# Windowed self-attention, causal cross-attention, then a capacity-limited top-2 mixture of experts

A Trainium2 kernel in raw Bass, and a series of changes to it. Each change is traced through the code, then its result is given.

PLAN is one sorted list of named segments, and each engine walks it in that order, running its own handlers and meeting the others through semaphores. Sixteen attention units, windowed "s" and causal "c", compute scores by query into the two nat banks, where the vector engine takes negated row maxima, and scores by key into the two byk banks, which feed the exponentials and PV. Other matrix products rotate through three work banks, whose turn numbers in WORK_TURN are matched by work_full and work_free. Pool builds the masks once, signals masks_ready, and later scatters routed tokens to DRAM and adds expert outputs back. Sixteen expert passes follow, overlapping the last units, and a final normalisation is stored per batch.

## The inputs

The reference program's inputs, by name, type and shape:

~~~text
x: float32 [8, 256, 256]
ctx_1024: float32 [8, 256, 256]
L0_attn_Wqkv: float32 [768, 256]
L0_attn_bqkv: float32 [768]
L0_attn_Wo: float32 [256, 256]
L0_attn_bo: float32 [256]
L0_xattn_Wq: float32 [256, 256]
L0_xattn_bq: float32 [256]
L0_xattn_Wk: float32 [256, 256]
L0_xattn_bk: float32 [256]
L0_xattn_Wv: float32 [256, 256]
L0_xattn_bv: float32 [256]
L0_xattn_gamma: float32 [256]
L0_xattn_beta: float32 [256]
L0_ffn_w_router: float32 [256, 8]
L0_ffn_wi: float32 [8, 256, 1024]
L0_ffn_wo: float32 [8, 1024, 256]
~~~

## The kernel

This version passes the check below. Parts that the changes do not touch are left out, as marked.

~~~python
from contextlib import ExitStack
import concourse.bass as bass
from concourse import mybir
F32 = mybir.dt.float32
BF16 = mybir.dt.bfloat16
U32 = mybir.dt.uint32
ALU = mybir.AluOpType
ACT = mybir.ActivationFunctionType
AX = mybir.AxisListType.X
P = 128
B, T, D = 8, 256, 256
H, HD, WIN = 16, 16, 64
C = D // P
HC = H // C
QT = T // P
NT = B * QT
G = H // 4
Q_SLOTS = (0, 1, 0, 1, 2, 0)
K_SLOTS = (0, 0, 1, 1, 0, 2)
SIDE = len(Q_SLOTS) * 16
KR = 6 * HD
MR = 3
KEYS0 = {"s": 192, "c": 256}
JOBS = 3 * G
E, TOPK, CAP, F = 8, 2, 160, 1024
GROUPS = 2
GB = B // GROUPS
GT = NT // GROUPS
FC = F // P
REST = CAP - P
ZW = 2 * D // 8
NG = E * TOPK * GT
ROW = D + 4
TOKENS = NT * P
NO_TOKEN = 1e9
ID, GATE, ID4 = D, D + 1, D + 2
BAD = 4096.0
NEG = -3.0e38
EPS = 1e-5
UNITS = [("s", 0), ("s", 1), ("s", 2), ("s", 3), ("c", 0), ("s", 4), ("c", 1), ("s", 5), ("c", 2), ("s", 6), ("c", 3), ("s", 7),
         ("c", 4), ("c", 5), ("c", 6), ("c", 7)]
UNIT_OF = {u: k for k, u in enumerate(UNITS)}
PAIRS = 4
TOK = 3
X1S = 4
WSLOTS = 4
XES = 5
X_SLOT = (0, 1, 2, 3, 0, 1, 2, 0)
X_TURN = (1, 1, 1, 1, 2, 2, 2, 3)
X_BEFORE = {4: 0, 5: 1, 6: 2, 7: 4}
LOADS = ((-20, 0), (-17.3, 1), (-16, 2), (-5, 3), (-4, 4), (2, 5), (6, 6), (14, 7), (22, 8), (26, 9))
CLOSING = {
    14: ((198.8, "FQ"), (200.0, "R1"), (200.25, "L1"), (201.1, "R2"), (201.3, "L2"), (202.1, "XS"), (202.5, "XR"), (203.5, "RT")),
    15: ((207.1, "FQ"), (207.9, "R1"), (208.2, "L1"), (208.8, "R2"), (209.0, "L2"), (210.5, "XS"), (210.6, "XR"), (211.4, "RT")),
}
PASSES = [(e, 0) for e in range(E)] + [(e, 1) for e in reversed(range(E))]
def t_slot(k, j):
    last = len(UNITS) - 1
    if k == last:
        return 199.6 + 0.6 * j
    if k == last - 1 and j >= 6:
        return 194 + 0.6 * (j - 6)
    return first_slot(k) + 18 + j
def first_slot(k):
    return JOBS * k + (2 if k >= 4 else 0)
def in_order():
    plan = []
    def add(slot, name, k, n=0):
        plan.append((slot, len(plan), name, k, n))
    last = len(UNITS) - 1
    for k, (layer, b) in enumerate(UNITS):
        n0 = first_slot(k)
        if layer == "s":
            for later, earlier in X_BEFORE.items():
                if earlier == b:
                    add(n0 + 9.6, "LX", UNIT_OF["s", later])
            if b == 3:
                add(n0 + 9.7, "LC", UNIT_OF["c", 2])
            for at, name in ((-19, "QS"), (-18, "SQ"), (-17.5, "KS"), (-16.5, "SK"), (8.5, "VS"), (20, "XB"),
                             (34, "Y2"), (35, "WO"), (36, "R3"), (36.8, "L3")):
                add(n0 + at, name, k)
        else:
            if b + TOK < B:
                add(n0 + 11.1, "LC", UNIT_OF["c", b + TOK])
            late = 2 if b == B - 1 else 0
            for at, name in ((-19, "KC"), (-18, "CK"), (late - 11.5, "XC"), (late - 10.2, "QC"), (late - 9.2, "SC"), (late - 6, "XA"), (10, "VC")):
                add(n0 + at, name, k)
            for at, name in CLOSING.get(k, ((n0 + 33.3, "FQ"), (n0 + 34.4, "R1"), (n0 + 35.2, "L1"), (n0 + 37, "R2"), (n0 + 37.7, "L2"),
                                            (n0 + 39.4, "XS"), (n0 + 39.5, "XR"), (n0 + 40.9, "RT"))):
                add(at, name, k)
        for j in range(JOBS):
            add(n0 + j, "N", k, j)
            add(t_slot(k, j), "T", k, j)
        add(n0 + 12, "MP", k)
        add(n0 + 14 if k < last else 195.6, "MT", k)
        for g in range(G):
            add(n0 + 22.2 + 3 * g if k < last - 1 else t_slot(k, 3 * g + 2) + (1.1 if g < G - 1 else 0.5), "PV", k, g)
        add(n0 + 32.6 if k < last - 1 else (198.6, 206.9)[k - last + 1], "YA", k)
        add(n0 + 32.9 if k < last - 1 else (198.7, 207.0)[k - last + 1], "YB", k)
    for at, i in LOADS:
        add(at, "LD", i)
    end = first_slot(UNIT_OF["c", GB - 1]) + 41
    for at, name in ((end, "GA"), (end + 1, "GP"), (end + 2, "GC"), (end + 3, "GD")):
        add(at, name, 0)
    for at, name in ((211.5, "GA"), (212.6, "GP"), (212.8, "GC"), (213.0, "GD")):
        add(at, name, 1)
    for i in range(TOPK * GT):
        add(end + 3.1 + 0.75 * i, "GS", 0, i)
        add(213.1 + 0.6 * i, "GS", 1, i)
    begin = [194.9, 201.2, 207.5, 213.4]
    while len(begin) < len(PASSES) + 1:
        begin.append(begin[-1] + 5.4)
    h_slots = {0: (194.9, 195.9, 197.2), 1: (201.2, 203.0, 204.8), 2: (208.4, 209.6, 210.4)}
    e_slots = {0: (199.0, 199.2, 199.5), 1: (207.3, 208.6, 209.2), 2: (212.2, 213.2, 216.2), 3: (begin[4] + 0.8, begin[4] + 0.81, 222.3)}
    t_slots = {0: 194.0, 1: 198.9, 2: 207.2, 3: 211.0}
    l_slots = {0: 184.5, 1: 185.5, 2: 196.9, 3: 200.0, 4: 204.9, 5: 209.3, 6: 216.3, 7: 222.4}
    for x in range(len(PASSES)):
        t = begin[x]
        for name, at in zip(("H0", "H1", "H2"), h_slots.get(x, (t, t + 2, t + 3.2))):
            add(at, name, x)
        add(t_slots.get(x, begin[x - 1] + 2.6), "XT", x)
        add(l_slots.get(x, begin[x - 3] + 1.9), "EL", x)
        t = begin[x + 1]
        for name, at in zip(("EY", "EV", "ES"), e_slots.get(x, (t + 0.8, t + 0.81, t + 1.5))):
            add(at, name, x)
    for i in range(WSLOTS):
        add(first_slot(12 + i) + 30.5 if i < 2 else (197.3, 206.5)[i - 2], "WL", i)
        add(200.3 if i == 0 else begin[i + 1] + 1, "WL", i + WSLOTS)
        add(begin[E + i + 1] + 1, "WL", E + i)
    for c in range(GB):
        add(begin[E] + 4.2 + 0.1 * c, "FL", 0, c)
        for at, name in ((2.6, "FM"), (2.8, "FR"), (4.5, "FF"), (4.6, "FN"), (4.9, "FS")):
            add(begin[E + 1 + c] + at, name, 0, c)
        add(begin[-1] + 1.6 + 0.01 * c, "FL", 1, c)
        for at, name in ((0, "FM"), (0.1, "FR"), (1.3, "FF"), (1.4, "FN"), (1.5, "FS")):
            add(begin[-1] + 2 + c + at, name, 1, c)
    return [seg[2:] for seg in sorted(plan)]
PLAN = in_order()
WORK_SEGS = ("QS", "KS", "VS", "KC", "XC", "QC", "VC", "FQ", "XR", "RT", "MT", "YA", "YB", "Y2", "WO", "GP", "XT", "H0", "H1", "H2", "EY")
WB = 3
WORK_TURN = {seg[0:2]: (i % WB, i // WB) for i, seg in enumerate(seg for seg in PLAN if seg[0] in WORK_SEGS)}
def weights_of(i):
    e = i if i < E else 2 * WSLOTS + 3 - i
    return e, e % WSLOTS
def weight_turn(e, n):
    return 1 if e < WSLOTS and n == 0 else 2 if e >= WSLOTS else 3
def attention_and_experts(nc: bass.Bass, a, out):
    with ExitStack() as ctx:
        def sb(name, shape, dt=F32):
            return ctx.enter_context(nc.sbuf_tensor(name, shape, dt))
        def sem(name):
            return ctx.enter_context(nc.semaphore(name))
        def sems(name, n):
            return [sem(f"{name}{i}") for i in range(n)]
        work = [ctx.enter_context(nc.psum_tensor(f"work{i}", [P, 512], F32)) for i in range(WB)]
        nat = [ctx.enter_context(nc.psum_tensor(f"nat{i}", [P, 512], F32)) for i in range(2)]
        byk = [ctx.enter_context(nc.psum_tensor(f"byk{i}", [P, 512], F32)) for i in range(2)]
        pv = ctx.enter_context(nc.psum_tensor("pv", [P, 512], F32))
        ident = sb("ident", [P, P])
        identb = sb("identb", [P, P], BF16)
        causal_q = sb("causal_q", [P, 1, P], BF16)
        window_q = sb("window_q", [P, 1, P], BF16)
        window_q1 = sb("window_q1", [P, 1, 192], BF16)
        causal_k = sb("causal_k", [P, 1, P], BF16)
        window_k0 = sb("window_k0", [P, 1, 192], BF16)
        window_k1 = sb("window_k1", [P, 1, P], BF16)
        mq0 = {"s": window_q, "c": causal_q}
        mq1 = {"s": window_q1, "c": causal_q}
        mk0 = {"s": window_k0, "c": causal_k}
        mk1 = {"s": window_k1, "c": causal_k}
        ws = sb("ws", [P, C, 3 * D])
        woT = sb("woT", [P, C, D])
        wc = {n: sb(f"w{n}_c", [P, C, D]) for n in "qkv"}
        bias = sb("bias", [P, 4 * C])
        rows = sb("rows", [P, 5, D])
        bv = {"s": rows[:, 0, :], "c": rows[:, 1, :]}
        bo, gamma, beta = (rows[:, i, :] for i in (2, 3, 4))
# ... lines 178 to 187 left out
        PAIR_U = H * T
# ... lines 189 to 235 left out
        def flat(tile, names):
            return tile[tuple([slice(None)] * len(tile.shape))].rearrange(f"p {names} -> p ({names})")
# ... lines 238 to 252 left out
        x_dram = nc.dram_tensor("expert_x", [E * GROUPS * CAP, ROW], F32).ap()
        y_dram = nc.dram_tensor("token_y", [TOKENS + P + P // 4, D], F32).ap()
# ... lines 255 to 282 left out
        def wait(eng, semaphore, value):
            if value > 0:
                eng.wait_ge(semaphore, value)
        def computed(eng, name, k):
            b, n = WORK_TURN[name, k]
            eng.wait_ge(work_full[b], n + 1)
            return work[b]
        def emptied(eng, name, k):
            b, n = WORK_TURN[name, k]
            eng.wait_ge(work_free[b], n + 1)
        def released(name, k):
            return work_free[WORK_TURN[name, k][0]]
        def last_t(eng, k):
            eng.wait_ge(byk_full[(JOBS - 1) % 2], (JOBS * k + JOBS - 1) // 2 + 1)
        def walk(handlers):
            for name, k, n in PLAN:
                f = handlers.get(name)
                if f is not None:
                    layer, b = UNITS[k]
                    f(k, n, layer, b)
        def x_T(b):
            return xT[:, X_SLOT[b], :, :] if X_SLOT[b] < TOK else cT[:, TOK - 1, :, :]
        block = ctx.enter_context(nc.Block())
        @block.sync
        def _(sp):
# ... lines 308 to 310 left out
            def LX(k, n, layer, b):
                computed(sp, "VS", UNIT_OF["s", X_BEFORE[b]])
                sp.dma_start(x_T(b), a["x_T"][b]).then_inc(x_in[X_SLOT[b]], 16)
# ... lines 314 to 326 left out
            def side_q(k, n, layer, b):
                stack_side("q", k)
# ... lines 329 to 335 left out
            def MT(k, n, layer, b):
                emptied(sp, "MT", k)
                for i in range(MR):
                    sp.dma_start(stack["q", k % PAIRS][KR + i:KR + i + 1, :, :], mT[i * H:(i + 1) * H, k % 2, :])\
                        .then_inc(m_rows[k % 2], 16)
            def EL(x, _, layer, b):
# ... lines 342 to 345 left out
                if x % E == 0:
                    for k in range(TOPK):
                        for half in range(2):
                            sp.wait_ge(put_done[k][half], GT // 2 * 16 * (n + 1))
                if x == 3:
                    for k in (14, 15):
# ... lines 352 to 359 left out
            y_v = y_dram[0:TOKENS, :].rearrange("(t p) d -> p t d", p=P)
            def XS(k, n, layer, b):
                sp.wait_ge(x2_ready, b + 1)
                sp.dma_start(y_v[:, b * QT:(b + 1) * QT, :], xres[:, b * QT:(b + 1) * QT, 0:D]).then_inc(x2_stored, 16)
# ... lines 364 to 369 left out
            def FS(n, c, layer, _):
                b = n * GB + c
                sp.wait_ge(out_ready, b + 1)
                sp.dma_start(out_v[:, b * QT:(b + 1) * QT, :], xres[:, b * QT:(b + 1) * QT, 0:D]).then_inc(out_stored, 16)
# ... lines 374 to 376 left out
        def _(pe):
            def work_job(name, k, emit):
                b, n = WORK_TURN[name, k]
                wait(pe, work_free[b], n)
                emit(work[b]).then_inc(work_full[b], 1)
            def transposes(bank, srcs):
                for i, src in enumerate(srcs):
                    last = nc.tensor.transpose(bank[:, i * P:(i + 1) * P], src, ident[:, :])
                return last
            def by_feature(bank, w, m0, tokens):
                for m in range(C):
                    for c in range(C):
                        last = nc.tensor.matmul(bank[:, m * T:(m + 1) * T], w[:, c, m0 + m * P:m0 + (m + 1) * P], tokens[:, c, :],
                                                start=(c == 0), stop=(c == C - 1))
                return last
            def by_token(bank, w, n0, tokens):
                for t in range(QT):
                    for c in range(C):
# ... lines 395 to 397 left out
            def QS(k, n, layer, b):
                if b == 0:
                    pe.wait_ge(ws_in, 16)
                pe.wait_ge(x_in[X_SLOT[b]], 16 * X_TURN[b])
                work_job("QS", k, lambda bank: by_feature(bank, ws, 0, x_T(b)))
            def KS(k, n, layer, b):
                work_job("KS", k, lambda bank: by_feature(bank, ws, D, x_T(b)))
            def VS(k, n, layer, b):
                if b == 0:
                    pe.wait_ge(w_s_v_in, 16)
                work_job("VS", k, lambda bank: by_token(bank, ws, 2 * D, x_T(b)))
            def KC(k, n, layer, b):
                if b == 0:
                    pe.wait_ge(wc_in["k"], 16)
                pe.wait_ge(c_in[b % TOK], 16 * (b // TOK + 1))
                work_job("KC", k, lambda bank: by_feature(bank, wc["k"], 0, cT[:, b % TOK, :, :]))
            def VC(k, n, layer, b):
                if b == 0:
                    pe.wait_ge(wc_in["v"], 16)
                work_job("VC", k, lambda bank: by_token(bank, wc["v"], 0, cT[:, b % TOK, :, :]))
            def XC(k, n, layer, b):
                pe.wait_ge(x1_ready, b + 1)
                work_job("XC", k, lambda bank: transposes(
                    bank, [x1[:, b % X1S, t, c * P:(c + 1) * P] for c in range(C) for t in range(QT)]))
            def QC(k, n, layer, b):
                if b == 0:
                    pe.wait_ge(wc_in["q"], 16)
                emptied(pe, "XC", k)
                work_job("QC", k, lambda bank: by_feature(bank, wc["q"], 0, x1_T))
            def bank_scores(bank, mask, heads, w, at, emit_pair):
                mw = mask.shape[2]
                nc.tensor.matmul(bank[:, 0:heads * w].rearrange("p (h t) -> p h t", t=w)[:, :, at:at + mw], identb[:, :],
                                 mask[:, :, :].broadcast_to([P, heads, mw]), start=True, stop=False, skip_group_check=True)
                for i in range(heads):
                    lhsT, rhs = emit_pair(i)
                    last = nc.tensor.matmul(bank[:, i * w:(i + 1) * w], lhsT, rhs, start=False, stop=(i == heads - 1), skip_group_check=True)
                return last
            def N(k, j, layer, b):
                q, ks = stack["q", k % PAIRS], stack["k", k % PAIRS]
                if j == 0:
                    if k == 0:
                        pe.wait_ge(masks_ready, 1)
                    pe.wait_ge(stacked["q"][k % PAIRS], SIDE * (k // PAIRS + 1))
                    pe.wait_ge(stacked["k"][k % PAIRS], SIDE * (k // PAIRS + 1))
                job = JOBS * k + j
                wait(pe, nat_free[job % 2], job // 2)
                g, i = divmod(j, 3)
                bank = nat[job % 2]
                if i == 0:
                    h0 = 4 * g
                    last = bank_scores(bank, mq0[layer], 4, P, 0, lambda h: (q[0:KR, h0 + h, 0:P], ks[0:KR, h0 + h, 0:P]))
                else:
                    h0, w = 4 * g + 2 * (i - 1), KEYS0[layer]
                    last = bank_scores(bank, mq1[layer], 2, w, w - mq1[layer].shape[2],
                                       lambda h: (q[0:KR, h0 + h, P:T], ks[0:KR, h0 + h, T - w:T]))
                last.then_inc(nat_full[job % 2], 1)
            def MT(k, n, layer, b):
                pe.wait_ge(mp_ready, k + 1)
                def emit(bank):
                    o = bank[:, :].bitcast(BF16)
                    for t in range(QT):
# ... lines 459 to 461 left out
            def T_(k, j, layer, b):
# ... lines 463 to 467 left out
                job = JOBS * k + j
                wait(pe, exp_ready, job - 1)
                g, i = divmod(j, 3)
                bank = byk[job % 2]
# ... lines 472 to 474 left out
                else:
                    h0 = 4 * g
                    last = bank_scores(bank, mk1[layer], 4, P, 0, lambda h: (ks[0:KR + MR, h0 + h, P:T], q[0:KR + MR, h0 + h, P:T]))
                last.then_inc(byk_full[job % 2], 1)
            def PV(k, g, layer, b):
                pe.wait_ge(exp_ready, JOBS * k + 3 * g + 3)
                if g == 0:
                    if layer == "s":
# ... lines 483 to 495 left out
            def Y1(name, t):
                def handle(k, n, layer, b):
                    pe.wait_ge(yT_ready, 2 * (k + 1))
                    work_job(name, k, lambda bank: transposes(bank, [yT[:, g, t * P:(t + 1) * P] for g in range(G)]))
                return handle
            def FQ(k, n, layer, b):
                work_job("FQ", k, lambda bank: transposes(
                    bank, [fq[:, b % X1S, c, t * P:(t + 1) * P] for t in range(QT) for c in range(C)]))
            def Y2(k, n, layer, b):
                pe.wait_ge(ynat_ready, b + 1)
                work_job("Y2", k, lambda bank: transposes(
                    bank, [ynat["s"][:, t, c * P:(c + 1) * P] for c in range(C) for t in range(QT)]))
            def WO(k, n, layer, b):
                if b == 0:
                    pe.wait_ge(w_s_o_in, 16)
                emptied(pe, "Y2", k)
                work_job("WO", k, lambda bank: by_token(bank, woT, 0, yn_T))
            def XR(k, n, layer, b):
                pe.wait_ge(x2_ready, b + 1)
                work_job("XR", k, lambda bank: transposes(
                    bank, [xres[:, b * QT + t, c * P:(c + 1) * P] for c in range(C) for t in range(QT)]))
            def RT(k, n, layer, b):
                if b == 0:
                    pe.wait_ge(wr_in, 16)
# ... lines 520 to 526 left out
                work_job("RT", k, emit)
            def GP(n, _, layer, b):
                pe.wait_ge(pool_consts, 1)
                pe.wait_ge(choice_ready, n + 1)
                def emit(bank):
                    nc.tensor.matmul(bank[:, 0:NG], tri[:, :], choice[:, n, :], start=True, stop=True)
                    return nc.tensor.matmul(bank[:, NG:2 * NG], onesb[:, :], choice[:, n, :], start=False, stop=True, skip_group_check=True)
# ... lines 534 to 557 left out
            def EY(x, _, layer, b):
                e, n = PASSES[x]
                pe.wait_ge(wo_in[e % WSLOTS], 16 * weight_turn(e, n))
                for name in ("H0", "H1", "H2"):
                    emptied(pe, name, x)
                def emit(bank):
                    for f in range(FC):
                        nc.tensor.matmul(bank[:, 0:D], hT[x % 2][:, f, 0:P], wo[e % WSLOTS][:, f, :], start=(f == 0), stop=(f == FC - 1))
                    for f in range(FC):
                        for j in range(4):
                            mm = nc.tensor.matmul(bank[32 * j:32 * j + REST, D:D + ZW], hT[x % 2][:, f, P:CAP],
                                                  wo[e % WSLOTS][:, f, j * ZW:(j + 1) * ZW], start=(f == 0), stop=(f == FC - 1),
                                                  skip_group_check=True)
                    return mm
                work_job("EY", x, emit)
# ... lines 573 to 577 left out
        def _(act):
            nc.scalar.preload_act_table_set("natural_log_exp_and_others")
            def two(bank):
                return bank[:, :].rearrange("p (a b) -> p a b", a=2)
            def biased(dst, name, k, first, func):
                bank = computed(act, name, k)
                for m in range(C):
                    last = nc.scalar.activation(dst[:, m, :], bank[:, m * T:(m + 1) * T], func, bias=bias[:, first + m:first + m + 1])
                return last
            def parts_free(side, k):
                if k >= 2:
                    act.wait_ge(stacked[side][(k - 2) % PAIRS], SIDE * ((k - 2) // PAIRS + 1))
            def QS(k, n, layer, b):
                if b == 0:
                    act.wait_ge(bias_in, 16)
                parts_free("q", k)
                biased(parts["q"][:, k % 2, 0, :, :], "QS", k, 0, ACT.Identity).then_inc(part0["q"], 1)
            def KS(k, n, layer, b):
                parts_free("k", k)
                biased(parts["k"][:, k % 2, 0, :, :], "KS", k, C, ACT.Identity).then_inc(part0["k"], 1)
# ... lines 598 to 618 left out
            def MT(k, n, layer, b):
                bank = computed(act, "MT", k)
                wait(act, m_rows[k % 2], 16 * MR * (k // 2))
                nc.scalar.activation(mT[:, k % 2, :], bank[0:MR * H, :].bitcast(BF16)[:, 0:T], ACT.Copy).then_inc(released("MT", k), 1)
# ... lines 623 to 650 left out
            def R1(k, n, layer, b):
                rstd_of("c", 2 * b, rstd["c"][:, :], mv["c"][:, :, 1], lnv["c"][:, :])
            def R2(k, n, layer, b):
                rstd_of("c", 2 * b + 1, rstd["c"][:, :], mv["c"][:, :, 1], lnv["c"][:, :])
            def R3(k, n, layer, b):
                rstd_of("s", b, rstd["s"][:, :], mv["s"][:, :, 1], lnv["s"][:, :])
            def GC(n, _, layer, b):
                act.wait_ge(diff_ready, n + 1)
                nc.scalar.activation(expd[:, n * GT:(n + 1) * GT, :], diff[:, n * GT:(n + 1) * GT, :], ACT.Exp).then_inc(expd_ready, 1)
# ... lines 660 to 691 left out
            def clear(k, n, layer, b):
                if b == 0:
                    act.wait_ge(zeros_ready, 1)
                    nc.scalar.dma_start(x_dram.rearrange("(p n a) d -> p n (a d)", p=P, a=4),
                                        no_rows.unsqueeze(1).broadcast_to([P, E * GROUPS * CAP // P // 4, 4 * ROW])).then_inc(cleared, 16)
            def XT(x, _, layer, b):
                bank = computed(act, "XT", x)
                if x >= 2:
                    computed(act, "H2", x - 2)
                nc.scalar.activation(xeT[x % 2][:, :, :], bank[:, 0:C * CAP].rearrange("p (c t) -> p c t", c=C), ACT.Copy)\
                    .then_inc(released("XT", x), 1)
            def hidden(name, features):
                def handle(x, _, layer, b):
# ... lines 705 to 711 left out
            def FR(n, c, layer, _):
                b = n * GB + c
                t = slice(b * QT, (b + 1) * QT)
                rstd_of("out", b, last_rstd[:, t], last_mv[:, t, 1], last_log[:, t])
# ... lines 716 to 726 left out
        def _(dve):
            V = nc.vector
            seq = [0]
            def link(ins):
                seq[0] += 1
                ins.then_inc(dve_seq, 1)
                dve.wait_ge(dve_seq, seq[0])
# ... lines 734 to 749 left out
            def SQ(k, n, layer, b):
                split_psum("q", "QS", k, b, 0, resq)
            def SK(k, n, layer, b):
                split_psum("k", "KS", k, b, C, res_sk)
            def LD(i, n, layer, b):
                if i in (2, 3):
                    link(V.memset(vone["sc"[i - 2]][:, :, :, :, :], 1.0))
            def SC(k, n, layer, b):
                dve.wait_ge(part0["q"], k + 1)
                emptied(dve, "QC", k)
# ... lines 760 to 764 left out
            def v_out(name, k, layer, b):
                if b == 0:
                    dve.wait_ge(rows_in, 16)
                if b >= 2:
                    dve.wait_ge(pv_full, G * UNIT_OF[layer, b - 2] + G)
                bank = computed(dve, name, k)
                return V.tensor_tensor(vone[layer][:, b % 2, :, :, 0:HD], bank[:, :].rearrange("p (t h d) -> p t h d", t=QT, h=H),
                                       bv[layer].unsqueeze(1).broadcast_to([P, QT, D]).rearrange("p t (h d) -> p t h d", h=H), ALU.add)
            def VS(k, n, layer, b):
                v_out("VS", k, layer, b).then_inc(released("VS", k), 1)
            def VC(k, n, layer, b):
                v_out("VC", k, layer, b).then_inc(released("VC", k), 1)
            def N(k, j, layer, b):
                job = JOBS * k + j
                g, i = divmod(j, 3)
                bank = nat[job % 2]
                dve.wait_ge(nat_full[job % 2], job // 2 + 1)
                if i == 0:
                    dst, src = negm[:, k % 2, 0, 4 * g:4 * g + 4], bank[:, :].rearrange("p (h k) -> p h k", h=4)
                else:
                    w = KEYS0[layer]
                    dst = negm[:, k % 2, 1, 4 * g + 2 * i - 2:4 * g + 2 * i]
                    src = bank[:, 0:2 * w].rearrange("p (h k) -> p h k", h=2)
                V.tensor_reduce(dst, src, AX, ALU.max, negate=True).then_inc(nat_free[job % 2], 1)
            def MP(k, n, layer, b):
                for i in range(2):
                    dve.wait_ge(nat_free[i], JOBS // 2 * (k + 1))
                if k >= 2:
                    computed(dve, "MT", k - 2)
                m, p = negm[:, k % 2, :, :], [mp[:, k % 2, :, i * H:(i + 1) * H] for i in range(3)]
                link(V.tensor_copy(p[0], m))
                link(V.tensor_tensor(rm[:, :, :], m, p[0], ALU.subtract))
                link(V.tensor_copy(p[1], rm[:, :, :]))
                V.tensor_tensor(p[2], rm[:, :, :], p[1], ALU.subtract).then_inc(mp_ready, 1)
            def moments(layer):
                for t in range(QT):
# ... lines 801 to 810 left out
            def refine(layer, number):
                dve.wait_ge(rstd_ready[layer], number + 1)
                newton_step(rstd[layer][:, :], mv[layer][:, :, 1], newton[:, :])
            def Y1(name, t):
                def handle(k, n, layer, b):
                    bank = computed(dve, name, k)
                    if layer == "s" and b > 0:
                        computed(dve, "Y2", UNIT_OF["s", b - 1])
                    y = bank[:, :].rearrange("p (h d) -> p h d", h=H)
                    link(V.reciprocal(rec[:, t, :], y[:, :, HD]))
                    i = V.tensor_tensor(ynat[layer][:, t, :].rearrange("p (h d) -> p h d", h=H), y[:, :, 0:HD],
                                        rec[:, t, :].unsqueeze(2).broadcast_to([P, H, HD]), ALU.mult)
                    i.then_inc(released(name, k), 1)
                    if layer == "s" and t == QT - 1:
                        emptied(dve, "YA", k)
                        emptied(dve, "YB", k)
                        V.sem_inc(ynat_ready, 1)
                return handle
            def FQ(k, n, layer, b):
                bank = computed(dve, "FQ", k)
                for name in ("YA", "YB"):
                    emptied(dve, name, k)
                for t in range(QT):
# ... lines 834 to 836 left out
                    i = V.tensor_tensor(o, q, y, ALU.add)
                i.then_inc(released("FQ", k), 1)
                emptied(dve, "FQ", k)
                moments("c")
# ... lines 841 to 846 left out
                link(i)
            def L1(k, n, layer, b):
                refine("c", 2 * b)
                dve.wait_ge(x1b_ready, b + 1)
# ... lines 851 to 855 left out
            def scaled(layer, dst_of):
                for t in range(QT):
                    i = V.tensor_scalar(dst_of(t), r[layer][:, t, :], mv[layer][:, t, 0:1], rstd[layer][:, t:t + 1],
                                        ALU.subtract, ALU.mult)
                return i
            def L2(k, n, layer, b):
                refine("c", 2 * b + 1)
                scaled("c", lambda t: xres[:, b * QT + t, 0:D]).then_inc(x2_ready, 1)
# ... lines 864 to 870 left out
            def L3(k, n, layer, b):
                refine("s", b)
                scaled("s", lambda t: x1[:, b % X1S, t, :]).then_inc(x1_ready, 1)
            def RT(k, n, layer, b):
                bank = computed(dve, "RT", k)
                V.tensor_copy(logits[:, b * QT:(b + 1) * QT, :], bank[:, 0:QT * 8].rearrange("p (t e) -> p t e", t=QT))\
                    .then_inc(released("RT", k), 1)
            def GA(n, _, layer, b):
                emptied(dve, "RT", UNIT_OF["c", (n + 1) * GB - 1])
                tiles = slice(n * GT, (n + 1) * GT)
# ... lines 881 to 895 left out
                for k in range(TOPK):
                    i = V.scalar_tensor_tensor(out=slot[:, n, k * GT:(k + 1) * GT], in0=idxf[:, tiles, k],
                                               scalar=float(GROUPS * CAP), in1=gbase[:, n, k * GT:(k + 1) * GT], op0=ALU.mult, op1=ALU.add)
            def GC(n, _, layer, b):
                bank = computed(dve, "GP", n)
                upto, sums = bank[:, 0:NG], bank[:, NG:2 * NG]
                link(V.tensor_tensor_scan(before[:, :], goes_on[:, :], sums, 0.0, ALU.mult, ALU.add))
                link(V.tensor_tensor(before[:, :], before[:, :], sums, ALU.subtract))
                i = V.tensor_tensor(before[:, :], before[:, :], upto, ALU.add)
                i.then_inc(released("GP", n), 1)
                emptied(dve, "GP", n)
                link(V.tensor_tensor(before[:, :], before[:, :], choice[:, n, :], ALU.mult))
# ... lines 908 to 910 left out
                link(V.tensor_tensor(slot[:, n, :], slot[:, n, :], late[:, n, :], ALU.add))
                V.tensor_copy(put[:, n * TOPK * GT:(n + 1) * TOPK * GT], slot[:, n, :]).then_inc(routed, 1)
            def GD(n, _, layer, b):
                tiles = slice(n * GT, (n + 1) * GT)
                dve.wait_ge(expd_ready, n + 1)
                link(V.tensor_reduce(esum[:, tiles], expd[:, tiles, :], AX, ALU.add))
                link(V.reciprocal(esum[:, tiles], esum[:, tiles]))
                V.tensor_tensor(gates[:, tiles, :], expd[:, tiles, 0:TOPK], esum[:, tiles].unsqueeze(2).broadcast_to([P, GT, TOPK]), ALU.mult)\
                    .then_inc(gates_ready, 1)
            def H1(x, _, layer, b):
                bank = computed(dve, "H1", x)
                if x >= 2:
                    computed(dve, "EY", x - 2)
                V.tensor_scalar(hT[x % 2][:, 3:6, :], bank[:, 0:3 * CAP].rearrange("p (f t) -> p f t", f=3), 0.0, None, ALU.max)\
                    .then_inc(released("H1", x), 1)
            def EV(x, _, layer, b):
                bank = computed(dve, "EY", x)
                if x >= 2:
                    dve.wait_ge(y_stored[x % 2], 32 * (x // 2))
                x_e = xe[x % XES]
                if x == 0:
                    dve.wait_ge(pool_cols, 1)
                V.tensor_scalar(target[:, x % 2, 0:1], x_e[:, 0, ID:ID + 1], spare[:, 0:1], None, ALU.min)
                V.tensor_scalar(target[:, x % 2, 1:2], x_e[:, 1, ID4:ID4 + 1], quarter[:, :], spare[:, 1:2], ALU.add, ALU.min).then_inc(targets, 1)
                V.tensor_scalar(ye[x % 2][:, 1, 0:ZW], bank[:, D:D + ZW], x_e[:, 1, GATE:GATE + 1], None, ALU.mult)
                V.tensor_scalar(ye[x % 2][:, 0, :], bank[:, 0:D], x_e[:, 0, GATE:GATE + 1], None, ALU.mult).then_inc(released("EY", x), 1)
            def FM(n, c, layer, _):
                b = n * GB + c
                dve.wait_ge(got_in[c], 16 * (n + 1))
# ... lines 940 to 945 left out
                i.then_inc(var_ready["out"], 1)
            def FF(n, c, layer, _):
                b = n * GB + c
                dve.wait_ge(rstd_ready["out"], b + 1)
                tiles = slice(b * QT, (b + 1) * QT)
                newton_step(last_rstd[:, tiles], last_mv[:, tiles, 1], last_newton[:, tiles])
                V.scalar_tensor_tensor(out=last_shift[:, tiles], in0=last_mv[:, tiles, 0], scalar=-1.0, in1=last_rstd[:, tiles],
                                       op0=ALU.mult, op1=ALU.mult).then_inc(shift_ready, 1)
            walk({"LD": LD, "SQ": SQ, "SK": SK, "SC": SC, "VS": VS, "VC": VC, "N": N, "MP": MP, "YA": Y1("YA", 0), "YB": Y1("YB", 1),
                  "FQ": FQ, "L1": L1, "L2": L2, "WO": WO, "L3": L3, "RT": RT, "GA": GA, "GC": GC, "GD": GD,
                  "H1": H1, "EV": EV, "FM": FM, "FF": FF})
        @block.gpsimd
        def _(pool):
            g_ = nc.gpsimd
            seq = [0]
            def link(ins):
                seq[0] += 1
                ins.then_inc(pool_seq, 1)
                pool.wait_ge(pool_seq, seq[0])
            def keep(m, base, cm, step):
                return g_.affine_select(out=m[:, :, :], in_=m[:, :, :], compare_op=ALU.is_ge, fill=NEG, base=base,
                                        pattern=[[0, 1], [step, m.shape[2]]], channel_multiplier=cm)
            g_.memset(ident[:, :], 0.0)
            g_.memset(identb[:, :], 0.0)
            for m in (causal_q, window_q, window_q1, causal_k, window_k0, window_k1):
                last = g_.memset(m[:, :, :], 0.0)
            link(last)
            g_.affine_select(out=identb[:, :], in_=identb[:, :], compare_op=ALU.not_equal, fill=1.0, base=0,
                             pattern=[[-1, P]], channel_multiplier=1)
            g_.affine_select(out=ident[:, :], in_=ident[:, :], compare_op=ALU.not_equal, fill=1.0, base=0,
                             pattern=[[-1, P]], channel_multiplier=1).then_inc(ident_ready, 1)
            keep(causal_q, 0, 1, -1)
            keep(window_q, 0, 1, -1)
            keep(window_q1, P - WIN, 1, -1)
            keep(causal_k, 0, -1, 1)
            keep(window_k0, 0, -1, 1)
            link(keep(window_k1, 0, -1, 1))
            keep(window_q, WIN - 1, -1, 1)
            keep(window_q1, -1, -1, 1)
            keep(window_k0, WIN - 1, 1, -1)
            keep(window_k1, WIN - 1, 1, -1).then_inc(masks_ready, 1)
            g_.memset(no_rows, NO_TOKEN).then_inc(zeros_ready, 1)
            for j in range(P // REST):
                link(g_.memset(quarter[j * REST:(j + 1) * REST, :], float(j)))
            link(g_.iota(spare[:, 0:1], [[0, 1]], base=TOKENS, channel_multiplier=1, allow_small_or_imprecise_dtypes=True))
            link(g_.iota(spare[:, 1:2], [[0, 1]], base=4 * (TOKENS + P), channel_multiplier=1, allow_small_or_imprecise_dtypes=True))
            g_.memset(onesb[:, :], 1.0).then_inc(pool_cols, 1)
            g_.memset(tri[:, :], 1.0)
            g_.memset(goes_on[:, :], 1.0)
            for n in range(GROUPS):
# ... lines 996 to 1004 left out
            def put_gates(tile, tiles, k):
                g_.tensor_copy(xres[:, tile:tile + tiles, GATE], gates[:, tile:tile + tiles, k]).then_inc(ids_ready, 1)
            def CK(k, n, layer, b):
                pool.wait_ge(part0["k"], k + 1)
                emptied(pool, "KC", k)
                wait(pool, split["k"], k)
                p = [parts["k"][:, k % 2, i, :, :] for i in range(3)]
                link(g_.tensor_tensor(resk[:, :, :], fk[:, :, :], p[0], ALU.subtract))
                link(g_.tensor_copy(p[1], resk[:, :, :]))
                g_.tensor_tensor(p[2], resk[:, :, :], p[1], ALU.subtract).then_inc(split["k"], 1)
            def XB(k, n, layer, b):
                if b == 0:
                    pool.wait_ge(xres_in, 16)
                if b == 0:
                    pool.wait_ge(rows_in, 16)
                x_b = xres[:, b * QT:(b + 1) * QT, 0:D]
                g_.tensor_tensor(x_b, x_b, bo.unsqueeze(1).broadcast_to([P, QT, D]), ALU.add).then_inc(xb_ready, 1)
            def XA(k, n, layer, b):
                pool.wait_ge(x1_ready, b + 1)
                computed(pool, "XC", k)
                x1_b = x1[:, b % X1S, :, :]
                g_.tensor_tensor(x1_b, x1_b, beta.unsqueeze(1).broadcast_to([P, QT, D]), ALU.add).then_inc(x1b_ready, 1)
            def VC(k, n, layer, b):
                emptied(pool, "VC", k)
                v = vone["c"][:, b % 2, :, :, 0:HD]
                g_.tensor_scalar(v, v, 0.0, None, ALU.max).then_inc(v_ready, 1)
            def GS(n, i, layer, b):
                k, j = divmod(i, GT)
                half = j // (GT // 2)
                tile = n * GT + j
                if i == 0:
                    pool.wait_ge(routed, n + 1)
                    pool.wait_ge(gates_ready, n + 1)
                    pool.wait_ge(x2_ready, GB * (n + 1))
                    if n == 0:
                        pool.wait_ge(numbered, 1)
                        pool.wait_ge(cleared, 16)
                    put_gates(tile, GT, 0)
                    pool.wait_ge(ids_ready, 3 * n + 1)
                if k == 1 and j % (GT // 2) == 0:
                    pool.wait_ge(put_done[0][half], GT // 2 * 16 * (n + 1))
                    put_gates(tile, GT // 2, 1)
                    pool.wait_ge(ids_ready, 3 * n + half + 2)
                col = n * (TOPK * GT) + i
                pool.indirect_dma_start(out=x_dram, out_offset=bass.IndirectOffsetOnAxis(ap=put[:, col:col + 1], axis=0),
                                        in_=xres[:, tile, :], in_offset=None, bounds_check=E * GROUPS * CAP - 1, oob_is_err=False)\
                    .then_inc(put_done[k][half], 16)
            def ES(x, _, layer, b):
                emptied(pool, "EY", x)
                pool.wait_ge(targets, x + 1)
                if x % E == 0:
                    pool.wait_ge(x2_stored, 16 * GB * (x // E + 1))
                if x > 0:
                    pool.wait_ge(y_stored[(x - 1) % 2], 32 * ((x - 1) // 2 + 1))
                pool.indirect_dma_start(out=y_dram, out_offset=bass.IndirectOffsetOnAxis(ap=target[:, x % 2, 0:1], axis=0),
                                        in_=ye[x % 2][:, 0, :], in_offset=None, compute_op=ALU.add).then_inc(y_stored[x % 2], 16)
                pool.indirect_dma_start(out=y_dram.rearrange("n (j d) -> (n j) d", j=4),
                                        out_offset=bass.IndirectOffsetOnAxis(ap=target[:, x % 2, 1:2], axis=0),
                                        in_=ye[x % 2][:, 1, 0:ZW], in_offset=None, compute_op=ALU.add).then_inc(y_stored[x % 2], 16)
            walk({"CK": CK, "XB": XB, "XA": XA, "VC": VC, "GS": GS, "ES": ES})
def by_partition(a):
    import numpy as np
    n, m = a.shape
    return np.ascontiguousarray(a.reshape(n // P, P, m).transpose(1, 0, 2))
def by_place_in_head(a):
    import numpy as np
    shape = a.shape[:-1]
    return np.ascontiguousarray(np.moveaxis(a.reshape(shape + (HC, C, HD)), (-3, -2, -1), (-1, -3, -2)).reshape(shape + (D,)))
# ... lines 1073 to 1092 left out
def kernel(**inputs):
# ... lines 1094 to 1098 left out
    for name, array in laid_out({name: np.asarray(array) for name, array in inputs.items()}).items():
        arrays[f"in_{name}"] = np.ascontiguousarray(array)
        a[name] = nc.dram_tensor(f"in_{name}", array.shape, mybir.dt.from_np(array.dtype), kind="ExternalInput").ap()
    out = nc.dram_tensor("out", [B, T, D], F32, kind="ExternalOutput").ap()
# ... lines 1103 to 1106 left out
~~~

## The check

Each version is built for the chip and then run in the instruction-level simulator with its race detector on. The run must end, and the outputs must be finite and agree with the reference within bounds. A version can fail by a data race (a PSUM bank conflict among them), a semaphore race, a deadlock, NaN or inf, wrong values, a read of memory that it has not written, or a refusal by the build. The simulator fills memory that was never written with NaN and refuses most reads of bytes that still belong to an earlier tile.

## Change 1, to the kernel above

~~~diff
--- before.py
+++ after.py
@@ -22,6 +22,7 @@
 MR = 3
 KEYS0 = {"s": 192, "c": 256}
 JOBS = 3 * G
+HALF = P // 2
 E, TOPK, CAP, F = 8, 2, 160, 1024
 GROUPS = 2
 GB = B // GROUPS
@@ -40,6 +41,10 @@
 UNITS = [("s", 0), ("s", 1), ("s", 2), ("s", 3), ("c", 0), ("s", 4), ("c", 1), ("s", 5), ("c", 2), ("s", 6), ("c", 3), ("s", 7),
          ("c", 4), ("c", 5), ("c", 6), ("c", 7)]
 UNIT_OF = {u: k for k, u in enumerate(UNITS)}
+N_JOBS = {"s": 2 * G, "c": 3 * G}
+N_BASE = [0]
+for unit in UNITS:
+    N_BASE.append(N_BASE[-1] + N_JOBS[unit[0]])
 PAIRS = 4
 TOK = 3
 X1S = 4
@@ -89,8 +94,9 @@
                                             (n0 + 39.4, "XS"), (n0 + 39.5, "XR"), (n0 + 40.9, "RT"))):
                 add(at, name, k)
         for j in range(JOBS):
-            add(n0 + j, "N", k, j)
             add(t_slot(k, j), "T", k, j)
+        for j in range(N_JOBS[layer]):
+            add(n0 + j * JOBS / N_JOBS[layer], "N", k, j)
         add(n0 + 12, "MP", k)
         add(n0 + 14 if k < last else 195.6, "MT", k)
         for g in range(G):
@@ -160,7 +166,8 @@
         identb = sb("identb", [P, P], BF16)
         causal_q = sb("causal_q", [P, 1, P], BF16)
         window_q = sb("window_q", [P, 1, P], BF16)
-        window_q1 = sb("window_q1", [P, 1, 192], BF16)
+        window_q1 = sb("window_q1", [P, 1, P], BF16)
+        band_q = sb("band_q", [P, 1, P + HALF], BF16)
         causal_k = sb("causal_k", [P, 1, P], BF16)
         window_k0 = sb("window_k0", [P, 1, 192], BF16)
         window_k1 = sb("window_k1", [P, 1, P], BF16)
@@ -439,13 +446,23 @@
                         pe.wait_ge(masks_ready, 1)
                     pe.wait_ge(stacked["q"][k % PAIRS], SIDE * (k // PAIRS + 1))
                     pe.wait_ge(stacked["k"][k % PAIRS], SIDE * (k // PAIRS + 1))
-                job = JOBS * k + j
+                job = N_BASE[k] + j
                 wait(pe, nat_free[job % 2], job // 2)
-                g, i = divmod(j, 3)
+                g, i = divmod(j, N_JOBS[layer] // G)
                 bank = nat[job % 2]
                 if i == 0:
                     h0 = 4 * g
                     last = bank_scores(bank, mq0[layer], 4, P, 0, lambda h: (q[0:KR, h0 + h, 0:P], ks[0:KR, h0 + h, 0:P]))
+                elif layer == "s":
+                    h0 = 4 * g
+                    nc.tensor.matmul(bank[:, :].rearrange("p (h t) -> p h t", t=P), identb[:, :],
+                                     window_q1[:, :, :].broadcast_to([P, 4, P]), start=True, stop=False, skip_group_check=True)
+                    for h in range(4):
+                        for half in range(2):
+                            last = nc.tensor.matmul(bank[half * HALF:(half + 1) * HALF, h * P:(h + 1) * P],
+                                                    q[0:KR, h0 + h, P + half * HALF:P + (half + 1) * HALF],
+                                                    ks[0:KR, h0 + h, (half + 1) * HALF:(half + 1) * HALF + P],
+                                                    start=False, stop=(h == 3), skip_group_check=True)
                 else:
                     h0, w = 4 * g + 2 * (i - 1), KEYS0[layer]
                     last = bank_scores(bank, mq1[layer], 2, w, w - mq1[layer].shape[2],
@@ -775,12 +792,12 @@
             def VC(k, n, layer, b):
                 v_out("VC", k, layer, b).then_inc(released("VC", k), 1)
             def N(k, j, layer, b):
-                job = JOBS * k + j
-                g, i = divmod(j, 3)
+                job = N_BASE[k] + j
+                g, i = divmod(j, N_JOBS[layer] // G)
                 bank = nat[job % 2]
                 dve.wait_ge(nat_full[job % 2], job // 2 + 1)
-                if i == 0:
-                    dst, src = negm[:, k % 2, 0, 4 * g:4 * g + 4], bank[:, :].rearrange("p (h k) -> p h k", h=4)
+                if i == 0 or layer == "s":
+                    dst, src = negm[:, k % 2, i, 4 * g:4 * g + 4], bank[:, :].rearrange("p (h k) -> p h k", h=4)
                 else:
                     w = KEYS0[layer]
                     dst = negm[:, k % 2, 1, 4 * g + 2 * i - 2:4 * g + 2 * i]
@@ -788,7 +805,7 @@
                 V.tensor_reduce(dst, src, AX, ALU.max, negate=True).then_inc(nat_free[job % 2], 1)
             def MP(k, n, layer, b):
                 for i in range(2):
-                    dve.wait_ge(nat_free[i], JOBS // 2 * (k + 1))
+                    dve.wait_ge(nat_free[i], N_BASE[k + 1] // 2)
                 if k >= 2:
                     computed(dve, "MT", k - 2)
                 m, p = negm[:, k % 2, :, :], [mp[:, k % 2, :, i * H:(i + 1) * H] for i in range(3)]
@@ -967,7 +984,7 @@
                                         pattern=[[0, 1], [step, m.shape[2]]], channel_multiplier=cm)
             g_.memset(ident[:, :], 0.0)
             g_.memset(identb[:, :], 0.0)
-            for m in (causal_q, window_q, window_q1, causal_k, window_k0, window_k1):
+            for m in (causal_q, window_q, band_q, causal_k, window_k0, window_k1):
                 last = g_.memset(m[:, :, :], 0.0)
             link(last)
             g_.affine_select(out=identb[:, :], in_=identb[:, :], compare_op=ALU.not_equal, fill=1.0, base=0,
@@ -976,14 +993,20 @@
                              pattern=[[-1, P]], channel_multiplier=1).then_inc(ident_ready, 1)
             keep(causal_q, 0, 1, -1)
             keep(window_q, 0, 1, -1)
-            keep(window_q1, P - WIN, 1, -1)
+            keep(band_q, P - WIN, 1, -1)
             keep(causal_k, 0, -1, 1)
             keep(window_k0, 0, -1, 1)
             link(keep(window_k1, 0, -1, 1))
             keep(window_q, WIN - 1, -1, 1)
-            keep(window_q1, -1, -1, 1)
+            keep(band_q, -1, -1, 1)
             keep(window_k0, WIN - 1, 1, -1)
-            keep(window_k1, WIN - 1, 1, -1).then_inc(masks_ready, 1)
+            link(keep(window_k1, WIN - 1, 1, -1))
+            for half in range(2):
+                last = g_.tensor_copy(window_q1[half * HALF:(half + 1) * HALF, :, :], band_q[half * HALF:(half + 1) * HALF, :, half * HALF:half * HALF + P])
+                if half == 0:
+                    link(last)
+            last.then_inc(masks_ready, 1)
+            pool.wait_ge(masks_ready, 1)
             g_.memset(no_rows, NO_TOKEN).then_inc(zeros_ready, 1)
             for j in range(P // REST):
                 link(g_.memset(quarter[j * REST:(j + 1) * REST, :], float(j)))
~~~

Second-half "s" scores become one four-head job of 64-row query halves, numbered through N_BASE, and window_q1 is copied from band_q by two linked copies that end in masks_ready. Two things are to be checked: whether masks_ready rises only after every mask is final, and whether the half matmuls add onto the mask in matching rows and keys across the whole nat bank.

Six masks, band_q included, are zeroed and linked, then selected twice where windowed, up to `link(keep(window_k1, WIN - 1, 1, -1))`. All span 128 partitions, so one Q7 core serves each partition in order, and that link waits for all eight. The copies then write every row and column of window_q1. The first is linked; the second raises masks_ready, and Pool waits for it before the next memset. PE waits for it at k == 0, j == 0, so it finds final masks.

The mask matmul, start=True, covers 128 rows and 4 x 128 columns; eight matmuls with start=False add. Band row p is open at columns p + 1 to p + 64, column f being key 64 + f. Rows 0 to 63 hold columns 0 to 127 and read keys 64 to 191; rows 64 to 127 hold 64 to 191 and read 128 to 255. They match.

Counts follow: 8 "s" or 12 "c" jobs, half per bank. MP waits for `N_BASE[k + 1] // 2`, 4 at k = 0, after DVE's own eight jobs.

Verdict: it passes the check.

Result: the version passed the check.

## Change 2, to the kernel above

This one passes the check and is taken as given; a later change starts from it.

~~~diff
--- before.py
+++ after.py
@@ -67,7 +67,6 @@
     plan = []
     def add(slot, name, k, n=0):
         plan.append((slot, len(plan), name, k, n))
-    last = len(UNITS) - 1
     for k, (layer, b) in enumerate(UNITS):
         n0 = first_slot(k)
         if layer == "s":
@@ -83,49 +82,44 @@
             if b + TOK < B:
                 add(n0 + 11.1, "LC", UNIT_OF["c", b + TOK])
             late = 2 if b == B - 1 else 0
-            for at, name in ((-19, "KC"), (-18, "CK"), (late - 11.5, "XC"), (late - 10.2, "QC"), (late - 9.2, "SC"), (late - 6, "XA"), (10, "VC")):
+            for at, name in ((-19, "KC"), (-18, "CK"), (late - 11.5, "XC"), (late - 10.2, "QC"), (late - 9.2, "SC"), (late - 6, "XA"), (10, "VC"),
+                             (33.3, "FQ"), (34.4, "R1"), (35.2, "L1"), (37, "R2"), (37.7, "L2")):
                 add(n0 + at, name, k)
-            for at, name in CLOSING.get(k, ((n0 + 33.3, "FQ"), (n0 + 34.4, "R1"), (n0 + 35.2, "L1"), (n0 + 37, "R2"), (n0 + 37.7, "L2"),
-                                            (n0 + 39.4, "XS"), (n0 + 39.5, "XR"), (n0 + 40.9, "RT"))):
-                add(at, name, k)
+            for at, name in ((38.4, "XS"), (38.5, "XR"), (40, "RT")) if b == B - 1 else ((39.4, "XS"), (39.5, "XR"), (40.9, "RT")):
+                add(n0 + at, name, k)
         for j in range(JOBS):
             add(n0 + j, "N", k, j)
-            add(t_slot(k, j), "T", k, j)
+            add(n0 + 18 + j, "T", k, j)
         add(n0 + 12, "MP", k)
-        add(n0 + 14 if k < last else 195.6, "MT", k)
+        add(n0 + 14, "MT", k)
         for g in range(G):
-            add(n0 + 22.2 + 3 * g if k < last - 1 else t_slot(k, 3 * g + 2) + (1.1 if g < G - 1 else 0.5), "PV", k, g)
-        add(n0 + 32.6 if k < last - 1 else (198.6, 206.9)[k - last + 1], "YA", k)
-        add(n0 + 32.9 if k < last - 1 else (198.7, 207.0)[k - last + 1], "YB", k)
+            add(n0 + 22.2 + 3 * g, "PV", k, g)
+        add(n0 + 32.6, "YA", k)
+        add(n0 + 32.9, "YB", k)
     for at, i in LOADS:
         add(at, "LD", i)
-    end = first_slot(UNIT_OF["c", GB - 1]) + 41
-    for at, name in ((end, "GA"), (end + 1, "GP"), (end + 2, "GC"), (end + 3, "GD")):
-        add(at, name, 0)
-    for at, name in ((211.5, "GA"), (212.6, "GP"), (212.8, "GC"), (213.0, "GD")):
-        add(at, name, 1)
-    for i in range(TOPK * GT):
-        add(end + 3.1 + 0.75 * i, "GS", 0, i)
-        add(213.1 + 0.6 * i, "GS", 1, i)
-    begin = [194.9, 201.2, 207.5, 213.4]
+    for n in range(GROUPS):
+        end = first_slot(UNIT_OF[("c", (n + 1) * GB - 1)]) + 41
+        for at, name in ((0, "GA"), (1, "GP"), (2, "GC"), (3, "GD")):
+            add(end + at, name, n)
+        for i in range(TOPK * GT):
+            add(end + 3.1 + 0.75 * i, "GS", n, i)
+    begin = [195, 203, 210]
     while len(begin) < len(PASSES) + 1:
         begin.append(begin[-1] + 5.4)
-    h_slots = {0: (194.9, 195.9, 197.2), 1: (201.2, 203.0, 204.8), 2: (208.4, 209.6, 210.4)}
-    e_slots = {0: (199.0, 199.2, 199.5), 1: (207.3, 208.6, 209.2), 2: (212.2, 213.2, 216.2), 3: (begin[4] + 0.8, begin[4] + 0.81, 222.3)}
-    t_slots = {0: 194.0, 1: 198.9, 2: 207.2, 3: 211.0}
-    l_slots = {0: 184.5, 1: 185.5, 2: 196.9, 3: 200.0, 4: 204.9, 5: 209.3, 6: 216.3, 7: 222.4}
-    for x in range(len(PASSES)):
-        t = begin[x]
-        for name, at in zip(("H0", "H1", "H2"), h_slots.get(x, (t, t + 2, t + 3.2))):
-            add(at, name, x)
-        add(t_slots.get(x, begin[x - 1] + 2.6), "XT", x)
-        add(l_slots.get(x, begin[x - 3] + 1.9), "EL", x)
-        t = begin[x + 1]
-        for name, at in zip(("EY", "EV", "ES"), e_slots.get(x, (t + 0.8, t + 0.81, t + 1.5))):
-            add(at, name, x)
+    for x, t in enumerate(begin):
+        if x < len(PASSES):
+            add(t, "H0", x)
+            add(t + 2, "H1", x)
+            add(t + 3.2, "H2", x)
+            add(184.5 + x if x < 2 else begin[x - 2] + 1.9, "EL", x)
+            add(begin[0] - 1 if x == 0 else begin[x - 1] + 4, "XT", x)
+        if x > 0:
+            add(t + 0.8, "EY", x - 1)
+            add(t + 1.5, "ES", x - 1)
     for i in range(WSLOTS):
-        add(first_slot(12 + i) + 30.5 if i < 2 else (197.3, 206.5)[i - 2], "WL", i)
-        add(200.3 if i == 0 else begin[i + 1] + 1, "WL", i + WSLOTS)
+        add(first_slot(12 + i) + 30.5, "WL", i)
+        add(begin[i + 1] + 1, "WL", i + WSLOTS)
         add(begin[E + i + 1] + 1, "WL", E + i)
     for c in range(GB):
         add(begin[E] + 4.2 + 0.1 * c, "FL", 0, c)
@@ -923,7 +917,7 @@
                     computed(dve, "EY", x - 2)
                 V.tensor_scalar(hT[x % 2][:, 3:6, :], bank[:, 0:3 * CAP].rearrange("p (f t) -> p f t", f=3), 0.0, None, ALU.max)\
                     .then_inc(released("H1", x), 1)
-            def EV(x, _, layer, b):
+            def EY(x, _, layer, b):
                 bank = computed(dve, "EY", x)
                 if x >= 2:
                     dve.wait_ge(y_stored[x % 2], 32 * (x // 2))
@@ -953,7 +947,7 @@
                                        op0=ALU.mult, op1=ALU.mult).then_inc(shift_ready, 1)
             walk({"LD": LD, "SQ": SQ, "SK": SK, "SC": SC, "VS": VS, "VC": VC, "N": N, "MP": MP, "YA": Y1("YA", 0), "YB": Y1("YB", 1),
                   "FQ": FQ, "L1": L1, "L2": L2, "WO": WO, "L3": L3, "RT": RT, "GA": GA, "GC": GC, "GD": GD,
-                  "H1": H1, "EV": EV, "FM": FM, "FF": FF})
+                  "H1": H1, "EY": EY, "FM": FM, "FF": FF})
         @block.gpsimd
         def _(pool):
             g_ = nc.gpsimd
~~~

## Change 3, on top of change 1

~~~diff
--- before.py
+++ after.py
@@ -993,20 +993,14 @@
                              pattern=[[-1, P]], channel_multiplier=1).then_inc(ident_ready, 1)
             keep(causal_q, 0, 1, -1)
             keep(window_q, 0, 1, -1)
-            keep(band_q, P - WIN, 1, -1)
+            keep(window_q1, P - WIN, 1, -1)
             keep(causal_k, 0, -1, 1)
             keep(window_k0, 0, -1, 1)
             link(keep(window_k1, 0, -1, 1))
             keep(window_q, WIN - 1, -1, 1)
-            keep(band_q, -1, -1, 1)
+            keep(window_q1, -1, -1, 1)
             keep(window_k0, WIN - 1, 1, -1)
-            link(keep(window_k1, WIN - 1, 1, -1))
-            for half in range(2):
-                last = g_.tensor_copy(window_q1[half * HALF:(half + 1) * HALF, :, :], band_q[half * HALF:(half + 1) * HALF, :, half * HALF:half * HALF + P])
-                if half == 0:
-                    link(last)
-            last.then_inc(masks_ready, 1)
-            pool.wait_ge(masks_ready, 1)
+            keep(window_k1, WIN - 1, 1, -1).then_inc(masks_ready, 1)
             g_.memset(no_rows, NO_TOKEN).then_inc(zeros_ready, 1)
             for j in range(P // REST):
                 link(g_.memset(quarter[j * REST:(j + 1) * REST, :], float(j)))
~~~

The change drops the copies from band_q and the links around them, and applies the two window selects directly to the 128-column window_q1. Two things are to be checked: whether window_q1 is initialised before keep reads it as in_, and whether its columns in rows 64 to 127 mask the keys that the second half's matmuls read.

`keep` passes the same tensor as out and in_, and affine_select retains in_ wherever its condition holds. In the version it starts from, the zeroing loop names `(causal_q, window_q, band_q, causal_k, window_k0, window_k1)`; window_q1 got its contents from the two copies alone. The diff deletes those copies and leaves the loop unchanged, so band_q is still zeroed and window_q1 is not. Pool's `link(last)` then completes memsets that never touched window_q1. The first access is `keep(window_q1, P - WIN, 1, -1)`, which reads 128 rows of 128 unwritten columns. A chip would keep whatever bytes lay in the open positions.

The two selects open columns p + 1 to p + 64 of row p. The second half's matmuls read keys from 128, so column f there is key 128 + f, while row p is query 128 + p. Those rows need columns p - 63 to p: row 127 needs 64 to 127 but is opened only from 128, outside the tensor. This second fault acts only once PE passes masks_ready, after the selects, so the unwritten read is met first.

Verdict: it reads memory that it has not written, or goes out of bounds.

Result: the version read memory that it had not written, or went out of bounds.

~~~text
RuntimeError: Attempt to read data for sbuf tensor window_q1 (id: 10) accessed memory that's uninitialized
~~~

## Change 4, on top of change 2

~~~diff
--- before.py
+++ after.py
@@ -49,18 +49,7 @@
 X_TURN = (1, 1, 1, 1, 2, 2, 2, 3)
 X_BEFORE = {4: 0, 5: 1, 6: 2, 7: 4}
 LOADS = ((-20, 0), (-17.3, 1), (-16, 2), (-5, 3), (-4, 4), (2, 5), (6, 6), (14, 7), (22, 8), (26, 9))
-CLOSING = {
-    14: ((198.8, "FQ"), (200.0, "R1"), (200.25, "L1"), (201.1, "R2"), (201.3, "L2"), (202.1, "XS"), (202.5, "XR"), (203.5, "RT")),
-    15: ((207.1, "FQ"), (207.9, "R1"), (208.2, "L1"), (208.8, "R2"), (209.0, "L2"), (210.5, "XS"), (210.6, "XR"), (211.4, "RT")),
-}
 PASSES = [(e, 0) for e in range(E)] + [(e, 1) for e in reversed(range(E))]
-def t_slot(k, j):
-    last = len(UNITS) - 1
-    if k == last:
-        return 199.6 + 0.6 * j
-    if k == last - 1 and j >= 6:
-        return 194 + 0.6 * (j - 6)
-    return first_slot(k) + 18 + j
 def first_slot(k):
     return JOBS * k + (2 if k >= 4 else 0)
 def in_order():
@@ -159,7 +148,9 @@
         window_k0 = sb("window_k0", [P, 1, 192], BF16)
         window_k1 = sb("window_k1", [P, 1, P], BF16)
         mq0 = {"s": window_q, "c": causal_q}
-        mq1 = {"s": window_q1, "c": causal_q}
+        causal_q1 = sb("causal_q1", [P, 1, 256], BF16)
+        after_mask = sb("after_mask", [P, 2, 2, 256], BF16)
+        mq1 = {"s": window_q1, "c": causal_q1}
         mk0 = {"s": window_k0, "c": causal_k}
         mk1 = {"s": window_k1, "c": causal_k}
         ws = sb("ws", [P, C, 3 * D])
@@ -419,12 +410,14 @@
                 emptied(pe, "XC", k)
                 work_job("QC", k, lambda bank: by_feature(bank, wc["q"], 0, x1_T))
             def bank_scores(bank, mask, heads, w, at, emit_pair):
-                mw = mask.shape[2]
-                nc.tensor.matmul(bank[:, 0:heads * w].rearrange("p (h t) -> p h t", t=w)[:, :, at:at + mw], identb[:, :],
-                                 mask[:, :, :].broadcast_to([P, heads, mw]), start=True, stop=False, skip_group_check=True)
+                if mask is not None:
+                    mw = mask.shape[2]
+                    nc.tensor.matmul(bank[:, 0:heads * w].rearrange("p (h t) -> p h t", t=w)[:, :, at:at + mw], identb[:, :],
+                                     mask[:, :, :].broadcast_to([P, heads, mw]), start=True, stop=False, skip_group_check=True)
                 for i in range(heads):
                     lhsT, rhs = emit_pair(i)
-                    last = nc.tensor.matmul(bank[:, i * w:(i + 1) * w], lhsT, rhs, start=False, stop=(i == heads - 1), skip_group_check=True)
+                    last = nc.tensor.matmul(bank[:, i * w:(i + 1) * w], lhsT, rhs, start=(mask is None and i == 0), stop=(i == heads - 1),
+                                            skip_group_check=True)
                 return last
             def N(k, j, layer, b):
                 q, ks = stack["q", k % PAIRS], stack["k", k % PAIRS]
@@ -775,11 +768,16 @@
                 dve.wait_ge(nat_full[job % 2], job // 2 + 1)
                 if i == 0:
                     dst, src = negm[:, k % 2, 0, 4 * g:4 * g + 4], bank[:, :].rearrange("p (h k) -> p h k", h=4)
+                    V.tensor_reduce(dst, src, AX, ALU.max, negate=True).then_inc(nat_free[job % 2], 1)
                 else:
                     w = KEYS0[layer]
-                    dst = negm[:, k % 2, 1, 4 * g + 2 * i - 2:4 * g + 2 * i]
-                    src = bank[:, 0:2 * w].rearrange("p (h k) -> p h k", h=2)
-                V.tensor_reduce(dst, src, AX, ALU.max, negate=True).then_inc(nat_free[job % 2], 1)
+                    if job == 1:
+                        dve.wait_ge(masks_ready, 1)
+                    for h in range(2):
+                        head = 4 * g + 2 * i - 2 + h
+                        last = V.tensor_tensor_reduce(out=after_mask[:, job % 2, h, 0:w], in0=bank[:, h * w:(h + 1) * w], in1=mq1[layer][:, 0, :], scale=-1.0,
+                                                      scalar=-NEG, op0=ALU.add, op1=ALU.min, accum_out=negm[:, k % 2, 1, head:head + 1])
+                    last.then_inc(nat_free[job % 2], 1)
             def MP(k, n, layer, b):
                 for i in range(2):
                     dve.wait_ge(nat_free[i], JOBS // 2 * (k + 1))
@@ -961,7 +959,7 @@
                                         pattern=[[0, 1], [step, m.shape[2]]], channel_multiplier=cm)
             g_.memset(ident[:, :], 0.0)
             g_.memset(identb[:, :], 0.0)
-            for m in (causal_q, window_q, window_q1, causal_k, window_k0, window_k1):
+            for m in (causal_q, window_q, window_q1, causal_q1, causal_k, window_k0, window_k1):
                 last = g_.memset(m[:, :, :], 0.0)
             link(last)
             g_.affine_select(out=identb[:, :], in_=identb[:, :], compare_op=ALU.not_equal, fill=1.0, base=0,
@@ -971,6 +969,7 @@
             keep(causal_q, 0, 1, -1)
             keep(window_q, 0, 1, -1)
             keep(window_q1, P - WIN, 1, -1)
+            keep(causal_q1, P, 1, -1)
             keep(causal_k, 0, -1, 1)
             keep(window_k0, 0, -1, 1)
             link(keep(window_k1, 0, -1, 1))
~~~

The second-half maximum moves to per-head tensor_tensor_reduce calls that add mq1, with a new causal_q1 for "c"; bank_scores now accepts no mask, and unused schedule helpers go. Two things are to be checked: whether negm receives the negated masked maximum given the masks that both PE's N and the vector engine apply, and whether nat_free rises only after both heads are read.

PE's N still passes `mq1[layer]` to bank_scores, so the bank holds score plus mask, and the vector engine adds mq1 again. Widths agree: 192 for window_q1, 256 for causal_q1, which `keep(causal_q1, P, 1, -1)` opens up to column 128 + p, the query's own key. An open key adds zero twice. A masked one, near -3e38 twice, overflows to minus infinity; scale=-1.0 makes it plus infinity, which ALU.min passes over. Each query's own key is open, so negm gets the finite negated maximum. after_mask, new here, is only an output. Zeroing and selecting causal_q1 precede masks_ready, which DVE awaits at job 1.

Each job issues head 0, then head 1, and `last.then_inc(nat_free[job % 2], 1)` sits on head 1. The Trainium skill (PSUM — Partial Sum Buffer) says VectorE's queue is strict FIFO, so head 0 goes through the engine ahead of head 1 and has been read when head 1 completes. One increment per job leaves 6 per bank and unit, matching MP's `JOBS // 2 * (k + 1)`; PE refills a bank, and its after_mask slot recurs, only afterwards.

Verdict: it passes the check.

Result: the version passed the check.
